# A change to a kernel

A Trainium2 kernel in raw Bass. Each change is traced through the code before it is run; then its result is given, and at the end why.

## The inputs

From the reference program:

~~~python
kernel_name = 'mk_perceiver_d2_seqx_r4_42bd12'
~~~

The reference program's inputs, by name, type and shape:

~~~text
x: float32 [1, 128, 256]
ctx_1024: float32 [1, 12544, 256]
mask_SxS_bc0: bool [128, 128]
L0_xattn_Wq: float32 [256, 256]
L0_xattn_Wk: float32 [256, 256]
L0_xattn_Wv: float32 [256, 256]
L0_xattn_hist_W: float32 [256, 512]
L0_xattn_hist_b: float32 [512]
L0_xattn_hist_ln_g: float32 [512]
L0_xattn_hist_ln_b: float32 [512]
L0_xattn_ctx_W1: float32 [512, 128]
L0_xattn_ctx_b1: float32 [128]
L0_xattn_ctx_W2: float32 [128, 1]
L0_xattn_ctx_b2: float32 [1]
L0_xattn_kg_W1: float32 [512, 256]
L0_xattn_kg_b1: float32 [256]
L0_xattn_kg_ln_g: float32 [256]
L0_xattn_kg_ln_b: float32 [256]
L0_xattn_kg_W2: float32 [256, 144]
L0_xattn_kg_b2: float32 [144]
L0_xattn_proj_W: float32 [256, 256]
L0_xattn_proj_b: float32 [256]
L0_attn_Wh: float32 [256, 256]
L0_attn_bh: float32 [256]
L0_attn_Wq: float32 [256, 256]
L0_attn_bq: float32 [256]
L0_attn_Wk: float32 [256, 256]
L0_attn_bk: float32 [256]
L0_attn_Wv: float32 [256, 256]
L0_attn_bv: float32 [256]
L0_attn_beta: float32 [256]
L0_attn_ln_w: float32 [256]
L0_attn_ln_b: float32 [256]
L0_attn_Wo: float32 [256, 256]
L0_attn_bo: float32 [256]
L0_ffn_Wg: float32 [16, 256]
L0_ffn_We_gate: float32 [16, 128, 256]
L0_ffn_We_up: float32 [16, 128, 256]
L0_ffn_We_down: float32 [16, 256, 128]
L0_ffn_Ws_gate: float32 [512, 256]
L0_ffn_Ws_up: float32 [512, 256]
L0_ffn_Ws_down: float32 [256, 512]
L0_ffn_Wsg: float32 [1, 256]
L1_xattn_Wq: float32 [256, 256]
L1_xattn_bq: float32 [256]
L1_xattn_Wo: float32 [256, 256]
L1_xattn_bo: float32 [256]
L1_attn_w_qkvff: float32 [1280, 256]
L1_attn_w_gated: float32 [256, 256]
L1_attn_b_gated: float32 [256]
L1_attn_w_proj: float32 [256, 256]
L1_attn_b_proj: float32 [256]
L1_attn_gn_w: float32 [256]
L1_attn_gn_b: float32 [256]
L1_attn_w_ff: float32 [256, 512]
L1_attn_rms_w: float32 [256]
L1_ffn_U1: float32 [256, 64]
L1_ffn_V1: float32 [64, 1024]
L1_ffn_b1: float32 [1024]
L1_ffn_U2: float32 [1024, 64]
L1_ffn_V2: float32 [64, 256]
L1_ffn_b2: float32 [256]
~~~

## The kernel

This version passes the check below. Parts that the changes do not touch are left out, as marked.

~~~python
from contextlib import ExitStack
import numpy as np
import concourse.bass as bass
from concourse import mybir
F32 = mybir.dt.float32
F32R = mybir.dt.float32r
U8 = mybir.dt.uint8
U32 = mybir.dt.uint32
ALU = mybir.AluOpType
ACT = mybir.ActivationFunctionType
AX_X = mybir.AxisListType.X
P = 128
T = 128
D = 256
KD = D // P
H = 16
HD = D // H
S = 12544
LN_EPS = 1e-5
NEG = -1.0e30
MIN_START = -3.0e38
CH = 256
NCH = S // CH
HB = CH // 2
PW = 2 * CH
NP = -(-NCH // 2)
GC = 8
GP = GC // 2
GW = GC * CH
GROUPS = [(8 * g, 8 * g + 8) for g in range(5)] + [(40, 44), (44, 48), (48, 49)]
NGR = len(GROUPS)
STEADY = 5
FRONT_SLOT = 12
C2 = 512
CT = C2 // P
SUM_AT, MAX_COL, N_STAT = 2 * CT, 2 * CT + 1, 2 * CT + 2
HEAD_SETS = ((0, 4), (11, 14), (4, 8), (14, 16), (8, 11))
SUM_SETS = {1: 5, 3: 6}
NTAP = 6
TAPS = (3, 4, 5, 0, 1, 2, 6, 7, 8)
ROW_TOKENS = D // HD
NG = H // 2
VW = HD + 1
TILES = S // P
UT = 4
UK = UT * P
EU = -(-TILES // UT)
EXPS = NG * EU
CHUNK = 1792
CHUNKS = S // CHUNK
STEP = 2
LEAD = 3
NPB = 6
VT = 8
VG = -(-TILES // VT)
MAX_ROW = 32
HEAD_ROWS = 3 * HD + 1
KEY_STORES = 16 * 3 * (D // P)
MAX_BANKS, FIRST_BANKS, EXP_BANKS, SUM_BANK = (0, 1, 2), (0, 1, 2, 3, 4, 5), (3, 5), 7
SCORE_BANKS = (0, 3, 5, 7)
EARLY = NG - 1
ROW_SETS = 4
OUT_BANKS = (3, 4, 5, 6)
E = 16
ER = 4
FH = 1024
class Steps:
    def __init__(self, sem, names):
        self.sem, self.names, self.at = sem, names.split(), 0
    def done(self, ins, name):
        assert self.names[self.at] == name, (self.names[self.at], name)
        self.at += 1
        ins.then_inc(self.sem, 1)
    def wait(self, eng, name):
        eng.wait_ge(self.sem, self.names.index(name) + 1)
def wait_at(eng, sem, value):
    if isinstance(value, int) and value <= 0:
        return
    eng.wait_ge(sem, value)
class Ring:
    def __init__(self, banks):
        self.banks, self.count = banks, 0
    def take(self):
        n = self.count
        self.count += 1
        return n, self.banks[n % len(self.banks)]
    def free(self, n):
        return n - len(self.banks) + 1
def max_banks(m):
    ring = FIRST_BANKS if m < EU else MAX_BANKS
    return [ring[(2 * m + hh) % len(ring)] for hh in range(2)]
def max_freed(m):
    return 2 * m + 2 - len(FIRST_BANKS if m < EU else MAX_BANKS)
def unit_tiles(u):
    return range(UT * u, min(UT * u + UT, TILES))
def step_plan():
    steps, placed, turned = [], EU + LEAD, 1
    for j in range(-(-EXPS // STEP)):
        exps = range(STEP * j, min(STEP * j + STEP, EXPS))
        turns = []
        if turned < NG and placed >= EU * (turned + 1):
            turns.append(turned)
            turned += 1
        steps.append((exps, turns))
        placed = min(EXPS, placed + len(exps))
    return steps
def pack_columns(parts):
    at, out = 0, {}
    for name, width in parts:
        out[name] = (at, width)
        at += width
    return out, at
PE_STEPS = """
# ... lines 114 to 119 left out
ACT_STEPS = """
g_w xT1 kT0 v0 kg_h kern_e
down0_0 down0_1 down0_2 down0_3 up0_0 up0_1 up0_2 up0_3 prob0_0 prob0_1 prob0_2 prob0_3 prob0_4 k_sig
kq1 e_gate s_gate_e silu0 silu1 silu2 silu3 silu4 q_stack kT5 ffT gate1 gn_root"""
POOL_STEPS = """
half_power v_ones rstd1 rstd_kg rstd2 rstd_att rstd3 rstd4 turned5 rstd5 rms5 rstd6"""
DVE_STEPS = """
# ... lines 127 to 132 left out
CONST_COLS, N_CONST = pack_columns([
    ("ident", P), ("same_head", P), ("shift_down", P), ("shift_up", P), ("sel_high", 4 * P), ("sel_low", 4 * P),
    ("iota", E)])
HIST_COLS, N_HIST = pack_columns([
# ... lines 137 to 142 left out
FFN_COLS, N_FFN = pack_columns([
    ("gate", KD * E * P), ("up", KD * E * P), ("down", E * D), ("s_gate", KD * 4 * P), ("s_up", KD * 4 * P),
    ("s_down", 4 * D)])
N_KG_ROWS = L0_ROWS["kg_b1"][1] + L0_ROWS["kg_b2"][1]
L0_PIECES = 6
L0_PIECE = -(-N_L0 // L0_PIECES)
FFN_PIECES = 4
FFN_PIECE = N_FFN // FFN_PIECES
XW_COLS, N_XW = pack_columns([("x_w", KD * D), ("x_b", KD)])
# ... lines 152 to 155 left out
V_COLS, N_V = pack_columns([("v1", FH), ("v2", D)])
TABLE_COLS, N_TABLES = pack_columns([("cos", 2 * D), ("sin", 2 * D), ("decay", H * T)])
def constants():
    out = np.zeros((P, N_CONST), np.float32)
    def put(name, values):
        at, width = CONST_COLS[name]
        out[:, at:at + width] = values
    r = np.arange(P)
    put("ident", np.eye(P))
    put("same_head", r[:, None] // HD == r[None, :] // HD)
    put("shift_down", r[:, None] + 1 == r[None, :])
# ... lines 167 to 179 left out
def tables():
# ... lines 181 to 188 left out
    sign = np.tile(np.array([-1, 1], f), half)
# ... lines 190 to 197 left out
def build_kernel(nc, k_scratch, v_scratch, ctx_t, x_in, mask_in, const_in, hist_in, l0_in, rows0_in, xw_in, x_bo_in, x_o_in, l1_in, rows1_in, v_in,
                 tables_in, out):
    with ExitStack() as outer:
        def sem(name):
            return outer.enter_context(nc.semaphore(name))
        def sb(name, shape, dt=F32, scope=outer):
            return scope.enter_context(nc.sbuf_tensor(name, shape, dt))
        bank = outer.enter_context(nc.psum_tensor("bank", [P, 8, 512], F32))
        const = sb("const", [P, N_CONST])
        x = sb("x", [P, D])
        xn = sb("xn", [P, D])
# ... lines 209 to 218 left out
        def part(tile, cols, name, k=None):
            at, width = cols[name]
            view = tile[:, at:at + width]
            return view if k is None else view.rearrange("p (k n) -> p k n", k=k)
        ident = part(const, CONST_COLS, "ident")
        same_head = part(const, CONST_COLS, "same_head")
        head_col = same_head.rearrange("p (h d) -> p h d", d=HD)[:, :, 0]
        iota = part(const, CONST_COLS, "iota")
        ab = ExitStack()
        w0 = sb("w_l0", [P, N_L0], scope=ab)
# ... lines 229 to 329 left out
        q_max = sb("q_max", [P, NG, T], F32R, scope=le)
        q_stack = sb("q_stack", [P, NG, T], F32R, scope=le)
        unit_max = sb("unit_max", [P, 2, EU, 2], scope=le)
        neg_max = sb("neg_max", [P, 2, 32], F32R, scope=le)
# ... lines 334 to 387 left out
        act_s = Steps(sem("act_steps"), ACT_STEPS)
# ... lines 389 to 395 left out
        def pair_width(i):
            return min(PW, S - i * PW)
        def group_of(i):
            return next(g for g, (lo, hi) in enumerate(GROUPS) if lo <= 2 * i < hi)
        def pairs_of(group):
            lo, hi = GROUPS[group]
            return range(lo // 2, -(-hi // 2))
        def pieces_of(group):
            lo, hi = GROUPS[group]
            at, width = lo % GC * CH, (hi - lo) * CH
            return [(part, c, at + part * GW // 2, min(GW // 2, width - part * GW // 2))
                    for part in range(-(-width // (GW // 2))) for c in range(CT)]
        def pieces_before(n):
            return sum(len(pieces_of(g)) for g, (lo, hi) in enumerate(GROUPS) if hi <= n)
        def w1_bank(i):
            return {NP - 3: 2, NP - 2: 3}.get(i, 5)
        PIECES = sum(len(pieces_of(g)) for g in range(NGR))
# ... lines 413 to 419 left out
        c_sc, c_exp, c_wt = sem("c_sc"), sem("c_exp"), sem("c_wt")
# ... lines 421 to 427 left out
        turn_at[0] = exp_ring.take()
        for exps, turns in step_plan():
            for e in exps:
                exp_at[e] = exp_ring.take()
            for s in turns:
# ... lines 433 to 435 left out
        def _(sp):
            sp.dma_start(const[:, :], const_in).then_inc(ld_const, 16)
            sp.dma_start(hw_W[:, :], hist_in[:, 0:KD * C2]).then_inc(ld_hist, 16)
            sp.dma_start(hw[:, :], hist_in[:, KD * C2:]).then_inc(ld_hist, 16)
            hist_src = ctx_t.rearrange("(k p) s -> p k s", p=P)
            def load_chunk(n):
                wait_at(sp, h_low, n - 1)
                sp.dma_start(hc_raw[:, n % 2], hist_src[:, :, n * CH:(n + 1) * CH]).then_inc(h_loaded[n % 2], 16)
            stacks = k_scratch.rearrange("(m h) r s -> m h r s", m=KD)
            def store_keys(n):
                sp.wait_ge(c_kl, n + 1)
                cols = slice(n * CH, (n + 1) * CH)
                for at, src in ((0, k_high), (HD, k_low), (MAX_ROW + 1, k_high)):
                    for m in range(KD):
                        sp.dma_start(stacks[m, :, at:at + HD, cols], src[:, n % 2, m].bitcast(F32)).then_inc(k_stored[n % 2], 16)
            def store_values(g):
                sp.wait_ge(c_vc, min(VT // 2 * (g + 1), NCH))
                tiles = min(VT, TILES - g * VT)
                sp.dma_start(v_scratch[:, :, g * VT * VW:(g * VT + tiles) * VW].rearrange("h p (k c) -> p h k c", c=VW),
                             vst[:, g % 2, :, 0:tiles, :]).then_inc(v_stored[g % 2], 16)
# ... lines 456 to 482 left out
            def load_keys(s, c):
                cols = slice(c * CHUNK, (c + 1) * CHUNK)
                if s >= 2:
                    sp.wait_ge(c_sc, exp_at[EU * (s - 2) + ((c + 1) * CHUNK - 1) // UK][0] + 1)
                for hh in range(2):
                    sp.dma_start(k_stack[s % 2][64 * hh:64 * hh + HEAD_ROWS, cols].bitcast(F32),
                                 k_scratch[2 * s + hh, :, cols]).then_inc(c_stack[s % 2][c], 16)
            def load_values(s):
                if s >= 2:
                    sp.wait_ge(c_wt, EU * (s - 1))
                sp.dma_start(vals[:, s % 2, :, 0:TILES * VW],
                             v_scratch[2 * s:2 * s + 2].rearrange("h p c -> p h c")).then_inc(c_vals[s % 2], 16)
# ... lines 495 to 520 left out
        def _(pe):
            def product(out_ap, pairs):
                for n, (lhs, rhs) in enumerate(pairs):
                    last = nc.tensor.matmul(out_ap, lhs, rhs, start=(n == 0), stop=(n == len(pairs) - 1))
                return last
# ... lines 526 to 529 left out
            def project(n, half):
                b = n % 2
                if half == 0:
                    pe.wait_ge(h_low, n + 1)
                wait_at(pe, h_nm, CT * (n - 2) + 2 * half + 2)
                for c in (2 * half, 2 * half + 1):
                    cols = slice(c * P, (c + 1) * P)
                    last = product(bank[:, 2 * b + half, (c % 2) * CH:(c % 2 + 1) * CH],
                                   [(w[:, k, cols], v[:, b, k]) for k in range(KD)
                                    for w, v in ((w_high, hc_high), (w_low, hc_high), (w_high, hc_low))])
                last.then_inc(h_proj, 1)
            def mean_square(n):
                pe.wait_ge(h_add1, n + 1)
                wait_at(pe, h_ve, n)
                wait_at(pe, h_rw, n)
                for s in range(2):
                    last = nc.tensor.matmul(bank[:, 4, CH + s:CH + s + 1], square1[:, s * HB:(s + 1) * HB],
                                            inv_width[:, 0:1], start=True, stop=True)
                last.then_inc(h_ms, 1)
            def spread_rstd(n):
                pe.wait_ge(h_rs, n + 1)
                wait_at(pe, h_rw, n)
                for s in range(2):
                    last = nc.tensor.matmul(bank[:, 4, s * HB:(s + 1) * HB], h_rstd[:, s:s + 1].broadcast_to([P, P]),
                                            ident, start=True, stop=True)
                last.then_inc(h_bc, 1)
            def weight_hidden(i, part_of):
                gb, at, width = i // GP % 2, i % GP * PW, pair_width(i)
                pe.wait_ge(h_eh, CT * i + 2 * part_of + 2)
                if part_of == 0 and i < NP - 3:
                    wait_at(pe, h_hid, i)
                if part_of == 0 and NP - 3 <= i < NP - 1:
                    pe.wait_ge(h_nm, CT * (NCH - 1))
                if part_of == 0 and i == NP - 1:
                    pe.wait_ge(h_hid, NP - 3)
                for c in (2 * part_of, 2 * part_of + 1):
                    last = nc.tensor.matmul(bank[:, w1_bank(i), 0:width], w1_hist[:, c, :], eh[:, gb, c, at:at + width],
                                            start=(c == 0), stop=(c == CT - 1))
                if part_of == 1:
                    last.then_inc(h_w1, 1)
            def weight_logit(i):
                width = pair_width(i)
                pe.wait_ge(h_hid, i + 1)
                wait_at(pe, h_lg, i)
                nc.tensor.matmul(bank[:, 6, 0:width], w2_wide[:, :], hidden[:, 0:width],
                                 start=True, stop=True).then_inc(h_w2, 1)
            def keys_product(n):
                b = n % 2
                wait_at(pe, c_vc, n)
                for m in range(KD):
                    cols = slice(m * P, (m + 1) * P)
                    last = product(bank[:, 7, m * CH:(m + 1) * CH],
                                   [(w[:, k, cols], v[:, b, k]) for k in range(KD)
                                    for w, v in ((x_high, hc_high), (x_low, hc_high), (x_high, hc_low))])
                last.then_inc(c_kp, 1)
            def values_turn(n):
                pe.wait_ge(c_kf, n + 1)
                for t in range(2):
                    for m in range(KD):
                        last = nc.tensor.transpose(bank[:, 7, t * D + m * P:t * D + (m + 1) * P],
                                                   k_full[:, n % 2, m, t * P:(t + 1) * P], ident)
                last.then_inc(c_vt, 1)
            dve_s.wait(pe, "x_parts")
            for n in range(NCH):
                project(n, 0)
                if 1 <= n:
                    mean_square(n - 1)
                    values_turn(n - 1)
                project(n, 1)
                if 1 <= n:
                    spread_rstd(n - 1)
                if n % 2 == 1 and 0 <= (n - 7) // 2:
                    weight_logit((n - 7) // 2)
                if 0 <= (n - 5) // 2:
                    weight_hidden((n - 5) // 2, (n - 5) % 2)
                keys_product(n)
            mean_square(NCH - 1)
            weight_hidden(NP - 3, 0)
            spread_rstd(NCH - 1)
            weight_hidden(NP - 3, 1)
            weight_logit(NP - 4)
            weight_hidden(NP - 2, 0)
            weight_hidden(NP - 2, 1)
            weight_logit(NP - 3)
            values_turn(NCH - 1)
            weight_hidden(NP - 1, 0)
            weight_hidden(NP - 1, 1)
            weight_logit(NP - 2)
            weight_logit(NP - 1)
            def stay_awake(n, at):
                for _ in range(n):
                    nc.tensor.matmul(bank[:, at, 0:P], ident, ident, start=True, stop=True)
            def turn(name_in, src, name_out, at=0, banks=None):
                dve_s.wait(pe, name_in)
                for k in range(KD):
                    last = nc.tensor.transpose(bank[:, at, k * P:(k + 1) * P], src[:, k * P:(k + 1) * P], ident)
                pe_s.done(last, name_out)
            def bias(rows, cols, name, lo=0, width=None):
                at, n = cols[name]
                width = n if width is None else width
                return (ones_row[0:1, :], rows[0:1, at + lo:at + lo + width])
            pe.wait_ge(ld_l0, 16 * L0_PIECES)
            pe.wait_ge(h_nm, CT * NCH)
            turn("xn1", xn, "xn1_t")
            act_s.wait(pe, "xT1")
            wq, wk, wv = (part(w0, L0_COLS, n, KD) for n in ("x_q", "x_k", "x_v"))
            for m in range(KD):
                product(bank[:, 1, m * T:(m + 1) * T], [(wq[:, k, m * P:(m + 1) * P], xT[:, k]) for k in range(KD)])
                product(bank[:, 2, m * T:(m + 1) * T], [(wk[:, k, m * P:(m + 1) * P], xT[:, k]) for k in range(KD)])
            pe_s.done(product(bank[:, 3, 0:D], [(xT[:, k], wv[:, k]) for k in range(KD)]), "qkv0")
            pe.wait_ge(ld_kg, 16)
            dve_s.wait(pe, "cc_wide")
            kg1, kg2 = part(w0, L0_COLS, "kg1", CT), part(w0, L0_COLS, "kg2", KD)
            pe_s.done(product(bank[:, 0, 0:D], [(cc_wide[:, c], kg1[:, c]) for c in range(CT)]
                              + [bias(rows_kg, L0_ROWS, "kg_b1")]), "kg1")
            dve_s.wait(pe, "q_blocks0")
            act_s.wait(pe, "kT0")
            for h in range(H):
                last = nc.tensor.matmul(bank[:, 4 + h // 4, (h % 4) * T:(h % 4 + 1) * T], q_blocks[:, h // 8, h % 8],
                                        kT[:, h // 8], start=True, stop=True)
                if h % 4 == 3:
                    pe_s.done(last, f"scores0_{h // 4}")
            act_s.wait(pe, "kg_h")
            for k in range(KD):
                last = nc.tensor.transpose(bank[:, 0, k * P:(k + 1) * P], kg_h[:, k * P:(k + 1) * P], ident)
            pe_s.done(last, "kg_t")
            dve_s.wait(pe, "kg_hT")
            pe_s.done(product(bank[:, 0, 0:H * 9], [(kg_hT[:, k], kg2[:, k]) for k in range(KD)]
                              + [bias(rows_kg, L0_ROWS, "kg_b2")]), "kg2")
            act_s.wait(pe, "v0")
            for n, name in ((0, "shift_down"), (1, "shift_up")):
                for b in range(4):
                    dve_s.wait(pe, f"att0_{b}")
                    if n == 1:
                        act_s.wait(pe, f"down0_{b}")
                    pe_s.done(nc.tensor.matmul(bank[:, 1 + b, :], part(const, CONST_COLS, name),
                                               att[:, 1, 4 * b:4 * b + 4, 1:T + 1], start=True, stop=True),
                              f"{name}{b}")
            tap_at = [0]
            def sum_taps(b):
                lo, hi = HEAD_SETS[b]
                for h in range(lo, hi):
                    for tap in TAPS:
                        n = tap_at[0]
                        tap_at[0] += 1
                        pe.wait_ge(c_tap, n + 1)
                        nc.tensor.matmul(bank[:, SUM_SETS[b], (h - lo) * T:(h - lo + 1) * T], ident,
                                         tap_part[:, n % NTAP, :], start=(tap == TAPS[0]),
                                         stop=(tap == TAPS[-1])).then_inc(c_acc, 1)
            def turn_probs(b):
                lo, hi = HEAD_SETS[b]
                act_s.wait(pe, f"prob0_{b}")
                for h in range(lo, hi):
                    last = nc.tensor.transpose(bank[:, b, (h - lo) * T:(h - lo + 1) * T], conv[:, h, :], ident)
                pe_s.done(last, f"prob_t{b}")
            def values0(b):
                dve_s.wait(pe, f"probT{b}")
                for h in range(*HEAD_SETS[b]):
                    last = nc.tensor.matmul(bank[:, 7, h * HD:(h + 1) * HD], probT[:, h, :], v0[:, h * HD:(h + 1) * HD],
                                            start=True, stop=True)
                return last
            sum_taps(1)
            turn_probs(0)
            sum_taps(3)
            pe.wait_ge(ld_rows0, 16)
            stay_awake(8, 4)
            turn_probs(1)
            turn_probs(2)
            values0(0)
            stay_awake(6, 4)
            turn_probs(3)
            values0(1)
            values0(2)
            stay_awake(14, 4)
            turn_probs(4)
            values0(3)
            pe_s.done(values0(4), "pv0")
            stay_awake(3, 6)
# ... lines 708 to 729 left out
            for m in range(KD):
                nc.tensor.matmul(bank[:, 5, m * P:(m + 1) * P], k_sig[:, m * P:(m + 1) * P], v_lin[:, m * P:(m + 1) * P],
                                 start=True, stop=True)
            for m in range(KD):
                last = nc.tensor.matmul(bank[:, 6, m:m + 1], k_sig[:, m * P:(m + 1) * P], ones[:, :],
                                        start=True, stop=True)
            pe_s.done(last, "kv1")
            stay_awake(4, 7)
            act_s.wait(pe, "kq1")
            dve_s.wait(pe, "kv_blocks")
            for m in range(KD):
                nc.tensor.matmul(bank[:, 1, m * 8:(m + 1) * 8], q_sig[:, m], k_sum[:, m], start=True, stop=True)
                last = nc.tensor.matmul(bank[:, 0, m * P:(m + 1) * P], q_sig[:, m], kv[:, m], start=True, stop=True)
            pe_s.done(last, "num_den")
            stay_awake(11, 6)
# ... lines 745 to 758 left out
            def expand(r):
                if r >= 2:
                    dve_s.wait(pe, f"hid{r - 2}")
                for n in range(ER):
                    wa, wb, c = (gate, up, r * ER + n) if r < E // ER else (sgate, sup, n)
                    product(bank[:, 2 + 2 * (r % 2), n * T:(n + 1) * T],
                            [(wa[:, k, c * P:(c + 1) * P], xT[:, k]) for k in range(KD)])
                    last = product(bank[:, 3 + 2 * (r % 2), n * T:(n + 1) * T],
                                   [(wb[:, k, c * P:(c + 1) * P], xT[:, k]) for k in range(KD)])
                pe_s.done(last, f"expand{r}")
            def contract(r):
                dve_s.wait(pe, f"hid{r}")
                if r >= 1:
                    dve_s.wait(pe, f"mixed{r - 1}")
                if r < E // ER:
                    for n in range(ER):
                        last = nc.tensor.matmul(bank[:, 6 + n // 2, (n % 2) * D:(n % 2 + 1) * D], hid[:, r % 2, n],
                                                down[:, r * ER + n], start=True, stop=True)
                else:
                    last = product(bank[:, 6, 0:D], [(hid[:, r % 2, n], sdown[:, n]) for n in range(4)])
                pe_s.done(last, f"contract{r}")
            ROUNDS = E // ER + 1
            pe.wait_ge(ld_ffn, 16 * FFN_PIECES)
            expand(0)
            for r in range(1, ROUNDS):
                expand(r)
                contract(r - 1)
            contract(ROUNDS - 1)
            stay_awake(10, 2)
            turn("xn4", xn, "xn4_t")
            stay_awake(1, 2)
            dve_s.wait(pe, "xT4")
            xw = part(x_wts, XW_COLS, "x_w", KD)
            for m in range(KD):
                last = product(bank[:, 1, m * T:(m + 1) * T],
                               [(xw[:, k, m * P:(m + 1) * P], xT[:, k]) for k in range(KD)])
            pe_s.done(last, "q4")
            stay_awake(4, 2)
            dve_s.wait(pe, "q4_high")
            for q in range(4):
                at, lo = ((5, 0), (6, 2 * T), (7, 0), (7, 2 * T))[q]
                out_q = bank[:, at, lo:lo + 2 * T]
                nc.tensor.matmul(out_q, part(const, CONST_COLS, "sel_high")[:, q * P:(q + 1) * P],
                                 q_h[:, :, :].bitcast(F32), start=True, stop=False)
                if q == 0:
                    dve_s.wait(pe, "q4_parts")
                pe_s.done(nc.tensor.matmul(out_q, part(const, CONST_COLS, "sel_low")[:, q * P:(q + 1) * P],
                                           q_l[:, :, :], start=False, stop=True), f"q4_stack{q}")
            head_rows = [slice(64 * hh, 64 * hh + HEAD_ROWS) for hh in range(2)]
            def maximum(m):
                s, u = divmod(m, EU)
                wait_at(pe, c_red, max_freed(m))
                lo, hi = u * UK, min(u * UK + UK, S)
                if u == 0 or (hi - 1) // CHUNK > (lo - 1) // CHUNK:
                    pe.wait_ge(c_stack[s % 2][(hi - 1) // CHUNK], 32 * (s // 2 + 1))
                for hh, at in enumerate(max_banks(m)):
                    last = nc.tensor.matmul(bank[:, at, 0:hi - lo], q_max[head_rows[hh], s, :],
                                            k_stack[s % 2][head_rows[hh], lo:hi], start=True, stop=True)
                last.then_inc(c_max, 1)
            def turn_maxima(s):
                n, at = turn_at[s]
                pe.wait_ge(c_hm, s + 1)
                wait_at(pe, c_exp, exp_ring.free(n))
                for hh in range(2):
                    row = 64 * hh + MAX_ROW
                    last = nc.tensor.matmul(bank[row:row + 32, at, 0:T], neg_max[:, hh, :].bitcast(F32), ident,
                                            start=True, stop=True)
                last.then_inc(c_sc, 1)
            def scores(e):
                s, u = divmod(e, EU)
                n, at = exp_at[e]
                if u == 0:
                    pe.wait_ge(c_exp, turn_at[s][0] + 1)
                wait_at(pe, c_exp, exp_ring.free(n))
                for t, k in enumerate(unit_tiles(u)):
                    for hh in range(2):
                        last = nc.tensor.matmul(bank[:, at + hh, t * T:(t + 1) * T],
                                                k_stack[s % 2][head_rows[hh], k * P:(k + 1) * P],
                                                q_stack[head_rows[hh], s, :], start=True, stop=True)
                last.then_inc(c_sc, 1)
            def weigh(e):
                s, u = divmod(e, EU)
                pe.wait_ge(c_exp, exp_at[e][0] + 1)
                if u == 0:
                    pe.wait_ge(c_vals[s % 2], 16 * (s // 2 + 1))
                    wait_at(pe, c_ev, s)
                for t, k in enumerate(unit_tiles(u)):
                    for hh in range(2):
                        at = 32 * (2 * hh + k % 2)
                        last = nc.tensor.matmul(bank[at:at + 32, SUM_BANK, 0:T],
                                                vals[:, s % 2, hh, k * VW:k * VW + 32],
                                                prob[:, e % NPB, hh, t * T:(t + 1) * T],
                                                start=(k < 2), stop=(k >= TILES - 2))
                last.then_inc(c_wt, 1)
            def turn_sums(pairs):
                for g in pairs:
                    pe.wait_ge(c_ev, g + 1)
                    last = nc.tensor.transpose(bank[:, g // 4, (g % 4) * P:(g % 4 + 1) * P], o_part[:, g, :], ident)
                last.then_inc(c_ot, 1)
            def turn_heads(places, name):
                for h, at in places:
                    last = nc.tensor.transpose(bank[:, at, (h % 4) * T:(h % 4 + 1) * T],
                                               o1[:, h, :, :].rearrange("p n d -> p (n d)"), ident)
                pe_s.done(last, name)
            dve_s.wait(pe, "q_max0")
            for m in range(EU):
                if m == 2:
                    dve_s.wait(pe, "q_stack0")
                maximum(m)
            act_s.wait(pe, "q_stack")
            stay_awake(5, 6)
            turn_maxima(0)
            maximum(EU)
            next_m = EU + 1
            waiting = []
            for exps, turns in step_plan():
                lead = min(LEAD, 1 + exps[0] // (4 * STEP))
                ahead = range(next_m, min(EXPS, exps[-1] + EU + lead + 1))
                next_m = max(next_m, ahead.stop)
                first = ahead[0:1] if exps[0] > 0 else ()
                for m in first:
                    maximum(m)
                for e in exps:
                    scores(e)
                for m in ahead[len(first):]:
                    maximum(m)
                done_now = []
                for e in waiting:
                    if done_now and e % EU == 0:
                        break
                    weigh(e)
                    done_now.append(e)
                waiting = waiting[len(done_now):] + list(exps)
                if waiting[0] % EU == EU - 1:
                    weigh(waiting.pop(0))
                for s in turns:
                    turn_maxima(s)
                if exps[0] == EU * EARLY + 9:
                    pe.wait_ge(c_red, 2 * EXPS)
                    turn_sums(range(EARLY))
                if exps[0] == EU * EARLY + 15:
                    dve_s.wait(pe, "o1_first")
                    turn_heads([(h, h // 4) for h in range(12)], "o1_early0")
                if exps[0] == EU * EARLY + 19:
                    dve_s.wait(pe, "o1T_first0")
                    turn_heads([(12, 0), (13, 0)], "o1_early1")
            for e in waiting:
                weigh(e)
            turn_sums(range(EARLY, NG))
            stay_awake(3, 4)
            dve_s.wait(pe, "o1")
            turn_heads([(14, 2), (15, 2)], "o1_t")
            stay_awake(2, 4)
            dve_s.wait(pe, "o1T_first1")
            dve_s.wait(pe, "o1T")
            pe.wait_ge(ld_xo, 16 * (ROW_SETS + 1))
            nc.tensor.matmul(bank[:, OUT_BANKS[0], 0:D], ones_row[:, :], x_bo[:, :], start=True, stop=False)
            for j in range(ROW_TOKENS // ROW_SETS):
                for g in range(ROW_SETS):
                    rows = slice(32 * g, 32 * g + HD)
                    last = nc.tensor.matmul(bank[:, OUT_BANKS[g], 0:D], o1T[rows, ROW_SETS * j + g::ROW_TOKENS],
                                            x_o[rows, j, :], start=(j == 0 and g > 0),
                                            stop=(j == ROW_TOKENS // ROW_SETS - 1))
            pe_s.done(last, "proj4")
            stay_awake(13, 2)
            turn("xn5", xn, "xn5_t")
            pe.wait_ge(ld_l1, 64)
            dve_s.wait(pe, "xT5")
            qkv, ff, gated, wp = (part(w1, L1_COLS, n, KD) for n in ("qkv", "ff", "gated", "proj"))
            wff = part(w1, L1_COLS, "w_ff", CT)
            stay_awake(7, 2)
            dve_s.wait(pe, "xr")
            for k in range(KD):
                last = nc.tensor.transpose(bank[:, 1, k * P:(k + 1) * P], xr[:, k * P:(k + 1) * P], ident)
            pe_s.done(last, "xr_t")
            stay_awake(1, 7)
            dve_s.wait(pe, "xrT")
            pe_s.done(product(bank[:, 3, :], [(xrT[:, k], qkv[:, k, 0:2 * D]) for k in range(KD)]), "qk5")
            pe_s.done(product(bank[:, 4, 0:D], [(xrT[:, k], qkv[:, k, 2 * D:3 * D]) for k in range(KD)]), "v5")
            for c in range(CT):
                last = product(bank[:, 5, c * T:(c + 1) * T],
                               [(ff[:, k, c * P:(c + 1) * P], xrT[:, k]) for k in range(KD)])
            pe_s.done(last, "ff5")
            dve_s.wait(pe, "rot")
            for n, at in ((0, 6), (1, 1)):
                for q in range(H // ROW_SETS):
                    lo = n * H + q * ROW_SETS
                    last = nc.tensor.transpose(bank[:, at, q * T:(q + 1) * T],
                                               turned5[:, lo:lo + ROW_SETS, :].rearrange("p h d -> p (h d)"), ident)
            pe_s.done(last, "rot_t")
            pe_s.done(product(bank[:, 2, 0:D], [(xT[:, k], gated[:, k]) for k in range(KD)]
                              + [bias(rows1, L1_ROWS, "b_gated")]), "gated5")
            act_s.wait(pe, "kT5")
            act_s.wait(pe, "ffT")
            dve_s.wait(pe, "qT5")
            for q in range(H // ROW_SETS):
                for g in range(ROW_SETS):
                    rows = slice(32 * g, 32 * g + HD)
                    last = nc.tensor.matmul(bank[:, SCORE_BANKS[g], q * T:(q + 1) * T], kT5[rows, q, :], qT5[rows, q, :],
                                            start=True, stop=True)
            pe_s.done(last, "scores5")
            for g in range(ROW_SETS):
                dve_s.wait(pe, f"scoreT{g}")
                for h in range(g, H, ROW_SETS):
                    last = nc.tensor.matmul(bank[:, 6, h * HD:(h + 1) * HD], scoreT[:, h, :], v1[:, h * HD:(h + 1) * HD],
                                            start=True, stop=True)
            pe_s.done(last, "y5")
            for c in range(CT):
                nc.tensor.matmul(bank[:, 1, 0:D], ffT[:, c], wff[:, c], start=(c == 0), stop=False)
            nc.tensor.matmul(bank[:, 1, 0:D], *bias(rows1, L1_ROWS, "b_proj"), start=False, stop=False)
            stay_awake(7, 4)
            turn("y5n", y, "y5_t")
# ... lines 971 to 984 left out
            for c in range(FH // P):
                last = nc.tensor.matmul(bank[:, 2 + c // 4, (c % 4) * T:(c % 4 + 1) * T], v1w[:, c * P:(c + 1) * P],
                                        pT[:, :], start=True, stop=True)
                if c % 4 == 3:
                    last.then_inc(c_h6, 1)
# ... lines 990 to 997 left out
        def _(act):
            own = [0]
            def link(ins):
                own[0] += 1
                ins.then_inc(act_own, 1)
                act.wait_ge(act_own, own[0])
            A = nc.scalar.activation
# ... lines 1005 to 1008 left out
            def high_part(n):
                act.wait_ge(h_loaded[n % 2], 16 * (n // 2 + 1))
                wait_at(act, h_proj, 2 * (n - 1))
                wait_at(act, c_kp, n - 1)
                A(hc_high[:, n % 2], hc_raw[:, n % 2], ACT.Copy).then_inc(h_high, 1)
            def hide_act(i):
                width = pair_width(i)
                act.wait_ge(h_w1, i + 1)
                wait_at(act, h_w2, i)
                A(hidden[:, 0:width], bank[:, w1_bank(i), 0:width], ACT.Gelu, bias=v_hist["b1"]).then_inc(h_hid, 1)
            def features(i, c):
                group, at, width = i // GP, i % GP * PW, pair_width(i)
                if at % (GW // 2) == 0 and group >= 2:
                    act.wait_ge(h_ws, 2 * CT * (group - 2) + CT * (at // (GW // 2)) + c + 1)
                act.wait_ge(h_nm, CT * min(2 * i + 1, NCH - 1) + c + 1)
                A(eh[:, group % 2, c, at:at + width], normed[:, i % 2, c, 0:width], ACT.Gelu,
                  bias=v_hist["beta"][:, c:c + 1], scale=v_hist["g"][:, c:c + 1]).then_inc(h_eh, 1)
            def squares(n, half):
                act.wait_ge(h_proj, 2 * n + half + 1)
                if half == 0:
                    wait_at(act, h_add2, n)
                for c in (2 * half, 2 * half + 1):
                    ins = A(square[:, c, :], bank[:, 2 * (n % 2) + half, (c % 2) * CH:(c % 2 + 1) * CH], ACT.Square,
                            bias=b_centered[:, c:c + 1])
                ins.then_inc(h_sq, 1)
            def widen(n):
                act.wait_ge(h_bc, n + 1)
                wait_at(act, h_nm, CT * n)
                A(rstd_wide[:, :], bank[:, 4, 0:CH], ACT.Copy).then_inc(h_rw, 1)
            def weights(group):
                lo, hi = GROUPS[group]
                gb, cols = lo // GC % 2, slice(lo % GC * CH, (lo % GC + hi - lo) * CH)
                act.wait_ge(h_gm, group + 1)
                A(logits[:, gb, cols], logits[:, gb, cols], ACT.Exp,
                  bias=group_stats[:, group, MAX_COL:MAX_COL + 1],
                  accum_out=group_stats[:, group, SUM_AT:SUM_AT + 1]).then_inc(h_p, 1)
            def keys_full(n):
                act.wait_ge(c_kp, n + 1)
                wait_at(act, c_vt, n - 1)
                wait_at(act, c_kl, n - 1)
                for m in range(KD):
                    ins = A(k_full[:, n % 2, m, :], bank[:, 7, m * CH:(m + 1) * CH], ACT.Identity, bias=xb[:, m:m + 1])
                ins.then_inc(c_kf, 1)
            def values_copy(n):
                group, at = divmod(2 * n, VT)
                act.wait_ge(c_vt, n + 1)
                if at == 0:
                    wait_at(act, v_stored[group % 2], 16 * (group // 2))
                if n == 0:
                    pool_s.wait(act, "v_ones")
                A(vst[:, group % 2, :, at:at + 2, 0:HD].rearrange("p h t d -> p t h d"),
                  bank[:, 7, :].rearrange("p (t h d) -> p t h d", t=2, h=H), ACT.Copy).then_inc(c_vc, 1)
            high_part(0)
            high_part(1)
            def group_before(n):
                group = (n - GC - 7) // GC
                return group if (n - GC - 7) % GC == 0 and 0 <= group < STEADY else None
            def feature_pair(n):
                i, second = divmod(n - 3, 2)
                if 0 <= i < NP:
                    features(i, 2 * second)
                    features(i, 2 * second + 1)
# ... lines 1071 to 1121 left out
            def taps(b):
                act_s.wait(act, "up0_3")
                dve_s.wait(act, "kernels")
                for h in range(*HEAD_SETS[b]):
                    for tap in TAPS:
                        n = tap_at[0]
                        tap_at[0] += 1
                        wait_at(act, c_acc, n - NTAP + 1)
                        A(tap_part[:, n % NTAP, :], att[:, tap // 3, h, tap % 3:tap % 3 + T], ACT.Copy,
                          scale=kern[:, h, tap:tap + 1]).then_inc(c_tap, 1)
            def probabilities(b):
                dve_s.wait(act, f"s_max{b}")
                for h in range(*HEAD_SETS[b]):
                    ins = A(conv[:, h, :], conv[:, h, :], ACT.Exp, bias=s_max[:, h:h + 1], accum_out=s_sum[:, h:h + 1])
                act_s.done(ins, f"prob0_{b}")
# ... lines 1137 to 1159 left out
            def by_pair(tile):
                return tile.rearrange("p (m q) t -> p q m t", m=KD)
            A(by_pair(q_max[:, :, :])[:, 1:4], stacked[:, 1:4], ACT.Copy)
            act_s.done(A(by_pair(q_stack[:, :, :])[:, 1:4], stacked[:, 1:4], ACT.Copy), "q_stack")
            def maxima_row(s):
                n, at = turn_at[s]
                act.wait_ge(c_sc, n + 1)
                if s == 0:
                    act_s.wait(act, "q_stack")
                    dve_s.wait(act, "q_stack0")
                for hh in range(2):
                    row = 64 * hh + MAX_ROW
                    ins = A(q_stack[row:row + 1, s, :], bank[row:row + 1, at, 0:T], ACT.Copy)
                ins.then_inc(c_exp, 1)
            def exponentials(e):
                n, at = exp_at[e]
                width = T * len(unit_tiles(e % EU))
                act.wait_ge(c_sc, n + 1)
                wait_at(act, c_wt, e - NPB + 1)
                A(prob[:, e % NPB, :, 0:width], bank[:, at:at + 2, 0:width], ACT.Exp).then_inc(c_exp, 1)
            def sums_copy(s):
                act.wait_ge(c_wt, EU * (s + 1))
                A(o_part[:, s, :], bank[:, SUM_BANK, 0:T], ACT.Copy).then_inc(c_ev, 1)
            A(table_now[:, :], ones[:, :], ACT.Exp)
            maxima_row(0)
            ready = None
            for exps, turns in step_plan():
                for e in exps:
                    exponentials(e)
                if ready is not None:
                    sums_copy(ready)
                    ready = None
                for s in turns:
                    maxima_row(s)
                for e in exps:
                    if e % EU == EU - 1 and e == exps[0]:
                        sums_copy(e // EU)
                    elif e % EU == EU - 1:
# ... lines 1198 to 1215 left out
        def _(pool):
            TT = nc.gpsimd.tensor_tensor
# ... lines 1218 to 1225 left out
            def low_part(n, b):
                pool.wait_ge(h_high, n + 1)
                wait_at(pool, h_ws, n - 2 * GC)
                TT(hc_low[:, b], hc_raw[:, b], hc_high[:, b].bitcast(F32), ALU.subtract).then_inc(h_low, 1)
            def deviation(n):
                pool.wait_ge(h_ve, n + 1)
                wait_at(pool, h_bc, n)
                TT(h_rstd[:, :], h_var[:, :], half_power[:, 0:1].broadcast_to([P, 2]), ALU.pow).then_inc(h_rs, 1)
            def power(name_in, name_out, to, of, which=0):
                dve_s.wait(pool, name_in)
                n = of.shape[1]
                pool_s.done(TT(to, of, half_power[:, which:which + 1].broadcast_to([P, n]), ALU.pow), name_out)
# ... lines 1238 to 1254 left out
        def _(dve):
            V = nc.vector
            own = [0]
            def link(ins):
                own[0] += 1
                ins.then_inc(dve_own, 1)
                dve.wait_ge(dve_own, own[0])
            def done(ins, name):
                dve_s.done(ins, name)
                dve_s.wait(dve, name)
# ... lines 1265 to 1284 left out
            def keys_parts(n):
                b = n % 2
                dve.wait_ge(c_kf, n + 1)
                wait_at(dve, k_stored[b], KEY_STORES * (n // 2))
                V.tensor_copy(k_high[:, b], k_full[:, b]).then_inc(c_kh, 1)
                dve.wait_ge(c_kh, n + 1)
                V.tensor_tensor(k_low[:, b], k_full[:, b], k_high[:, b].bitcast(F32), ALU.subtract).then_inc(c_kl, 1)
            def variance(n):
                dve.wait_ge(h_ms, n + 1)
                wait_at(dve, h_rs, n)
                V.tensor_scalar(h_var[:, :], bank[:, 4, CH:CH + 2], LN_EPS, None, ALU.add).then_inc(h_ve, 1)
            def add_squares(n):
                dve.wait_ge(h_sq, 2 * n + 2)
                wait_at(dve, h_add1, n)
                V.tensor_tensor(square2[:, :, :], square[:, 0:2, :], square[:, 2:4, :], ALU.add).then_inc(h_add2, 1)
                dve.wait_ge(h_add2, n + 1)
                wait_at(dve, h_ms, n)
                V.tensor_tensor(square1[:, :], square2[:, 0, :], square2[:, 1, :], ALU.add).then_inc(h_add1, 1)
            def normalise(n, half):
                b, at = n % 2, n % 2 * CH
                dve.wait_ge(h_rw, n + 1)
                for c in (2 * half, 2 * half + 1):
                    wait_at(dve, h_eh, CT * (n // 2 - 2) + c + 1)
                    V.scalar_tensor_tensor(out=normed[:, n // 2 % 2, c, at:at + CH],
                                           in0=bank[:, 2 * b + half, (c % 2) * CH:(c % 2 + 1) * CH],
                                           scalar=b_centered[:, c:c + 1], in1=rstd_wide[:, :],
                                           op0=ALU.add, op1=ALU.mult).then_inc(h_nm, 1)
            def logit(i):
# ... lines 1313 to 1320 left out
                if i == pairs_of(group)[-1]:
                    dve.wait_ge(h_lg, i + 1)
                    V.tensor_reduce(group_stats[:, group, MAX_COL:MAX_COL + 1],
                                    pair_max[:, gb, pairs_of(group)[0] % GP:i % GP + 1], AX_X,
                                    ALU.max, negate=True).then_inc(h_gm, 1)
            def weighted_sum(group, half, c, lo, width):
                gb = GROUPS[group][0] // GC % 2
                dve.wait_ge(h_p, group + 1)
                part_of = eh[:, gb, c, lo:lo + width]
                V.tensor_tensor_reduce(part_of, part_of, logits[:, gb, lo:lo + width], 1.0, 0.0, ALU.mult, ALU.add,
                                       group_stats[:, group, half * CT + c:half * CT + c + 1]).then_inc(h_ws, 1)
            def mask_rows():
                dve.wait_ge(ld_mask, 16)
                link(V.tensor_copy(masked[:, :], mask_bytes[:, :].bitcast(U8)))
                link(V.tensor_scalar(keep[:, :], masked[:, :], -1.0, 1.0, ALU.mult, ALU.add))
                link(V.tensor_scalar(masked[:, :], masked[:, :], NEG, None, ALU.mult))
                done(V.scalar_tensor_tensor(out=cap[:, :], in0=keep[:, :], scalar=-MIN_START, in1=masked[:, :],
                                            op0=ALU.mult, op1=ALU.add), "mask")
            def spread_x(name):
                dve.wait_ge(ld_small, 16)
                if name == "var1":
                    link(V.bn_stats(stats6[:, :], x[:, :]))
                    link(V.bn_aggr(mv[:, :], stats6[:, :]))
                    done(V.tensor_scalar(var_eps[:, :], mv[:, 1:2], LN_EPS, None, ALU.add), "var1")
                else:
                    pool_s.wait(dve, "rstd1")
                    done(V.tensor_scalar(xn[:, :], x[:, :], mv[:, 0:1], rstd[:, :], ALU.subtract, ALU.mult), "xn1")
# ... lines 1348 to 1409 left out
            def layer_stats(n, src):
                link(V.bn_stats(stats6[:, :], src))
                link(V.bn_aggr(mv[:, :], stats6[:, :]))
                done(V.tensor_scalar(var_eps[:, :], mv[:, 1:2], LN_EPS, None, ALU.add), f"var{n}")
            def norm_turn(n):
                layer_stats(n, x[:, :])
                pool_s.wait(dve, f"rstd{n}")
                done(V.tensor_scalar(xn[:, :], x[:, :], mv[:, 0:1], rstd[:, :], ALU.subtract, ALU.mult), f"xn{n}")
                pe_s.wait(dve, f"xn{n}_t")
                done(V.tensor_copy(xT[:, :, :], turned(0)), f"xT{n}")
            def turned(b):
                return bank[:, b, 0:D].rearrange("p (k t) -> p k t", k=KD)
            dve.wait_ge(ld_const, 16)
            def head_blocks(out, b, m, name=None):
                ins = V.tensor_tensor(out[:, m], b.unsqueeze(1).broadcast_to([P, 8, T]),
                                      head_col.unsqueeze(2).broadcast_to([P, 8, T]), ALU.mult)
                link(ins) if name is None else done(ins, name)
            def att_rows(b):
                pe_s.wait(dve, f"scores0_{b}")
                done(V.scalar_tensor_tensor(out=att[:, 1, 4 * b:4 * b + 4, 1:T + 1],
                                            in0=bank[:, 4 + b, :].rearrange("p (h t) -> p h t", t=T), scalar=HD ** -0.5,
                                            in1=keep[:, :].unsqueeze(1).broadcast_to([P, 4, T]),
                                            op0=ALU.mult, op1=ALU.mult), f"att0_{b}")
# ... lines 1433 to 1477 left out
            def conv_max(b):
                lo, hi = HEAD_SETS[b]
                mine = conv[:, lo:hi, :]
                taps_of = mine
                if b in SUM_SETS:
                    dve.wait_ge(c_acc, len(TAPS) * (hi - HEAD_SETS[1][0]))
                    taps_of = bank[:, SUM_SETS[b], 0:(hi - lo) * T].rearrange("p (h t) -> p h t", t=T)
                else:
                    dve.wait_ge(dve_own, own[0])
                link(V.tensor_tensor(mine, taps_of, cap[:, :].unsqueeze(1).broadcast_to([P, hi - lo, T]), ALU.min))
                done(V.tensor_reduce(s_max[:, lo:hi], mine, AX_X, ALU.max, negate=True), f"s_max{b}")
            def prob_turned(b):
                lo, hi = HEAD_SETS[b]
                pe_s.wait(dve, f"prob_t{b}")
                done(V.tensor_copy(probT[:, lo:hi, :], bank[:, b, 0:(hi - lo) * T].rearrange("p (h t) -> p h t", t=T)),
                     f"probT{b}")
# ... lines 1494 to 1560 left out
            def hidden_units(r):
                act_s.wait(dve, f"silu{r}")
                if r >= 2:
                    pe_s.wait(dve, f"contract{r - 2}")
                done(V.tensor_tensor(hid[:, r % 2], silu[:, r % 2],
                                     bank[:, 3 + 2 * (r % 2), :].rearrange("p (n t) -> p n t", t=T), ALU.mult), f"hid{r}")
# ... lines 1567 to 1596 left out
            done(V.tensor_copy(q_max[:, 0:NG:4, :], first), "q_max0")
            done(V.tensor_copy(q_stack[:, 0:NG:4, :], first), "q_stack0")
            def reduce_unit(m):
                s, u = divmod(m, EU)
# ... lines 1601 to 1605 left out
                if s == 0:
                    V.tensor_reduce(unit_max[:, 0, u, :], bank[:, at[0]:at[0] + 2, 0:width], AX_X, ALU.max,
                                    negate=True).then_inc(c_red, 2)
                else:
                    for hh in range(2):
                        V.tensor_reduce(unit_max[:, s % 2, u, hh:hh + 1], bank[:, at[hh], 0:width], AX_X, ALU.max,
                                        negate=True).then_inc(c_red, 1)
                if u == EU - 1:
                    dve.wait_ge(c_red, 2 * m + 2)
# ... lines 1615 to 1622 left out
            def weigh_sums(lo, hi, name):
                pairs, of_heads = slice(lo, hi), slice(2 * lo, 2 * hi)
                link(V.tensor_copy(acc[:, pairs, :, :], parts[:, pairs, 0:4:2, 0:VW]))
                link(V.tensor_tensor(acc[:, pairs, :, :], acc[:, pairs, :, :], parts[:, pairs, 1:4:2, 0:VW], ALU.add))
                link(V.reciprocal(o_den[:, of_heads], by_head[:, of_heads, HD]))
                shape = [P, 2 * (hi - lo), P // HD, HD]
                done(V.tensor_tensor(o1[:, of_heads, :, :], by_head[:, of_heads, 0:HD].unsqueeze(2).broadcast_to(shape),
                                     o_den[:, of_heads].unsqueeze(2).unsqueeze(3).broadcast_to(shape), ALU.mult), name)
# ... lines 1631 to 1706 left out
def kernel(**inputs):
# ... lines 1708 to 1710 left out
    def tiles(w):
        k, n = w.shape
        return w.reshape(k // P, P, n).transpose(1, 0, 2).reshape(P, -1)
    def column(v):
        return v.reshape(-1, P).T
    def row(v):
        return np.broadcast_to(v.reshape(1, -1), (P, v.size))
    by_head = np.arange(D).reshape(HD, H).T.reshape(-1)
    X, A, F = "L0_xattn_", "L0_attn_", "L0_ffn_"
# ... lines 1720 to 1736 left out
    C, R, L = "L1_xattn_", "L1_attn_", "L1_ffn_"
# ... lines 1738 to 1744 left out
    arrays = {
        "ctx_t": a["ctx_1024"][0].T, "x": a["x"][0], "mask": a["mask_SxS_bc0"].view(np.uint32), "const": constants(),
        "hist": hist, "l0": l0, "rows0": rows0, "xw": xw, "x_bo": a[C + "bo"][None], "x_o": a[C + "Wo"].T, "l1": l1, "rows1": rows1,
        "v": np.concatenate([a[L + "V1"], a[L + "V2"]], 1), "tables": tables(),
# ... lines 1749 to 1751 left out
    args = [nc.dram_tensor("in_" + k, v.shape, mybir.dt.from_np(v.dtype), kind="ExternalInput").ap() for k, v in arrays.items()]
    out = nc.dram_tensor("out_x", (T, D), F32, kind="ExternalOutput").ap()
    k_scratch = nc.dram_tensor("k_scratch", (H, HEAD_ROWS, S), F32, kind="Internal").ap()
    v_scratch = nc.dram_tensor("v_scratch", (H, P, TILES * VW), F32, kind="Internal").ap()
# ... lines 1756 to 1759 left out
~~~

## The check

Each version is built for the chip and then run in the instruction-level simulator with its race detector on. The run must end, and the outputs must be finite and agree with the reference within bounds. A version can fail by a data race, a semaphore race, a deadlock, NaN or inf, wrong values, a read of memory that it has not written, or a refusal by the build. The simulator fills memory that was never written with NaN and refuses most reads of bytes that still belong to an earlier tile.

## Change 1, to the kernel above

~~~diff
--- before.py
+++ after.py
@@ -619,6 +619,8 @@
             def stay_awake(n, at):
                 for _ in range(n):
                     nc.tensor.matmul(bank[:, at, 0:P], ident, ident, start=True, stop=True)
+            def stay_awake_wide(at):
+                nc.tensor.matmul(bank[:, at, 0:3 * P], ident, const[:, 0:3 * P], start=True, stop=True)
             def turn(name_in, src, name_out, at=0, banks=None):
                 dve_s.wait(pe, name_in)
                 for k in range(KD):
@@ -864,8 +866,11 @@
             for m in range(EU):
                 if m == 2:
                     dve_s.wait(pe, "q_stack0")
+                if m == 1:
+                    act_s.wait(pe, "q_stack")
+                if m > 0:
+                    stay_awake_wide(6)
                 maximum(m)
-            act_s.wait(pe, "q_stack")
             stay_awake(5, 6)
             turn_maxima(0)
             maximum(EU)
@@ -882,6 +887,8 @@
                     scores(e)
                 for m in ahead[len(first):]:
                     maximum(m)
+                    if exps[0] == 0:
+                        stay_awake_wide(SUM_BANK)
                 done_now = []
                 for e in waiting:
                     if done_now and e % EU == 0:
~~~

### Trace

1. The hunks in order.
- Hunk 1 defines `stay_awake_wide(at)`: one fp32 matmul into `bank[:, at, 0:384]`, with stationary `ident` and moving `const[:, 0:384]`.
- Hunk 2 moves `act_s.wait(pe, "q_stack")` from after the `EU` loop to m == 1, and adds a wide matmul into bank 6 before every `maximum(m)` with m > 0.
- Hunk 3 adds a wide matmul into bank 7 (`SUM_BANK`) after each `maximum` of the ahead list, only when `exps[0] == 0`.

2. Operand check. `const` starts with ident 0:128, same_head 128:256, shift_down 256:384. All come from the one load `sp.dma_start(const[:, :], const_in)`. PE has already used `ident` and `shift_down` through long chains behind `dve.wait_ge(ld_const, 16)`, so same_head has landed too. The output is 384 × 4 = 1536 bytes, inside one 2048-byte bank. Both operands are fp32 over 128 partitions. Legal and written.

3. Does the bank 6 write destroy query data? The q4 products write bank 5 at 0:256, bank 6 at 256:512, and bank 7 at 0:256 and 256:512. The wide write 0:384 overlaps bank 6 columns 256:384, which the old `stay_awake(5, 6)` at 0:128 did not. ACT reads `stacked[:, 1:4]` twice, for `q_max` and then `q_stack`, and the second carries the `q_stack` step. At m == 1 PE waits for that step before the first wide matmul. ACT is strict FIFO, so the earlier copy has ended as well. The view's definition is left out; `[:, 1:4]` matches the evenly spaced places 6+256, 7+0, 7+256, with `first` in bank 5. No printed reader of banks 6 or 7 remains after the step.

4. Can the earlier wait hang? ACT's q_stack copy needs the q4 stack products, all issued by PE before the loop. DVE's `q_max0` and `q_stack0` precede its reductions. `maxima_row(0)` follows `q_stack` in ACT order. No printed line makes `q_stack` need `c_max` or `c_red`. The lines just before the ACT copies are left out and are not guessed at. The threshold is unchanged and the counter is monotonic, so an earlier wait changes no meaning.

5. Do the maxima share bank 6? EU = ceil(98/4) = 25. For m < 25 the ring is banks 0..5: m = 0 gives 0,1; m = 1 gives 2,3; m = 2 gives 4,5; m = 12 gives 0,1; m = 24 gives 48 % 6 = 0, so 0,1. The printed s == 0 reduce reads `at[0]:at[0] + 2`, that is pairs 0-1, 2-3 or 4-5. DVE never reads bank 6 here, so there is no collision with a reduction. m = 2 still waits `q_stack0` before overwriting bank 5.

6. What follows in bank 6? `turn_at[0]` takes ring place 0, bank 3. `exp_at[0]` takes place 1, bank 5, so e = 0 scores write banks 5 and 6 and e = 1 writes 3 and 4. The matmuls to bank 6 precede the scores on PE, whose matmuls complete in program order, and every score has `start=True`. ACT reads bank 6 only after `c_sc`. Stale values and bits are overwritten.

7. Hunk 3 trips. For step 0, exps = 0,1 and lead = min(3, 1) = 1, so ahead = range(26, 28). `first` is empty, giving maximum(26), wide, maximum(27), wide: two bank 7 writes. Steps with `exps[0]` = 2 or more add none. Is bank 7 live? `waiting` is empty in step 0, so no `weigh` has begun. ACT may be running exponentials on banks 3 to 6 and DVE reductions on banks 0 to 2; neither is bank 7. The old query readers ended at `q_stack`.

8. Does the wide write spoil the sums? It sets the written bits of 384 columns. The Trainium skill's PSUM page states that a `first_mm` matmul clears the bank's bits over the quadrants it writes. For e = 0, k = 0 and hh = 0,1 write partitions 0 and 64 with `start=True`; k = 1 writes 32 and 96 with `start=True`. All four quadrants restart before accumulation. `sums_copy(0)` waits `c_wt` ≥ 25 and reads 0:128 only, and the last accumulation there is a real weigh.

9. Semaphores. Neither helper call increments anything. In `maximum`, `c_max` stays on its last real matmul, and ring indices do not change because no `take` is added. m = 25 still waits `max_freed` = 49 before banks 2 and 0.

10. Weighing. The riskiest access is the wide write over bank 6 columns 256:384, closed by the moved `act_s.wait(pe, "q_stack")`. Bank 7 is closed by the empty `waiting` list and `start=(k < 2)`. The remaining doubt is the left-out ACT lines. A pass is forecast.

Verdict before the run: it passes the check (chance of passing: 94 in 100).

### Result

The version passed the check. It also gave the right result on a Trainium2 chip.

## Why change 1 passed

A near version failed with a data race:

~~~text
PsumBankConflict: PSUM bank conflict (core 0): Activation READ(bank) and the earlier PE WRITE(bank) both use PSUM bank 6, partitions 0-31, and nothing orders them: the earlier instruction is PE instruction #2742 and engine Activation is only synchronized with PE instructions through #2731.
Prior Instruction I-4220 :  PE Matmult out=[dt.float32@bank_set+3072:[[4096, 128], [1, 384]]] in=[dt.float32@const_set:[[1552, 128], [1, 384]], dt.float32@const_set:[[1552, 128], [1, 128]]] start_tensor_calc=True stop_tensor_calc=True tile_size=(128, 128) tile_position=(0, 0) 
[cut]
~~~

From that version to this one:

~~~diff
--- before.py
+++ after.py
@@ -889,5 +889,5 @@
                     maximum(m)
                     if exps[0] == 0:
-                        stay_awake_wide(6)
+                        stay_awake_wide(SUM_BANK)
                 done_now = []
                 for e in waiting:
~~~

The easiest break is the filler in the `exps[0] == 0` trip. There PE has already issued `scores(0)` and `scores(1)`. `scores(0)` fills banks 5 and 6, and ACT reads both through `bank[:, at:at + 2, 0:width]`, gated only by `c_sc`. PE has no wait for `c_exp` between those scores and the filler. `stay_awake_wide(SUM_BANK)` writes bank 7, which nothing reads then: `weigh` has not begun because `waiting` is empty, and `sums_copy(0)` needs `c_wt` of 25. Each quadrant restarts with `start=(k < 2)`.

The near version wrote bank 6 instead. Its message shows an output at `bank_set+3072`, which is 6 × 512, with 384 columns, against an Activation read of bank 6. The read is likely `exponentials(0)`: eight matmuls of `scores(1)`, two of `maximum(26)` and one filler make 11, the distance from #2731 to #2742.

The rule comes from the message and from the Trainium skill's PSUM page: two engines must not be in one bank and quadrant unordered. The earlier fillers into bank 6 are kept safe by `act_s.wait(pe, "q_stack")` at m == 1 and by coming before the first scores on PE.

The trace in hindsight. The forecast was right. Step 7 decided it: bank 7 has no user in the first trip, while ACT may be reading banks 3 to 6. Recounted: ahead is range(26, 28), so two bank 7 writes; `max_freed(25)` is 52 - 3 = 49; m = 25 uses banks 2 and 0; m = 24 uses 0 and 1. Step 3 rested on the left-out definition of `stacked`, step 4 on left-out ACT lines, and step 6 on the left-out construction of `exp_ring`; the pass settles these doubts for the simulator, and the chip run also gave the right result. Step 10 ranked the bank 6 write first, while the near run shows that the bank choice in the last hunk mattered as much.

To carry over. When filler matmuls are added between real ones, list for each insertion point which banks another engine may still be reading from work already issued, and check that the filler's bank is none of them and is restarted before its next use.
